# A change to a kernel

A Trainium2 kernel in raw Bass. Each change is traced through the code before it is run; then its result is given, and at the end why.

## The inputs

From the reference program:

~~~python
kernel_name = 'mk_dlrm_tower_d1_rec_r8_e1c05f'
~~~

The reference program's inputs, by name, type and shape:

~~~text
dense_ctx: float32 [2048, 16]
ids: int32 [2048, 40]
tbl_0: float32 [12500, 64]
tbl_1: float32 [1000, 64]
tbl_2: float32 [1250, 64]
tbl_3: float32 [1000, 64]
tbl_4: float32 [12500, 64]
tbl_5: float32 [12500, 64]
tbl_6: float32 [1250, 64]
tbl_7: float32 [1250, 64]
tbl_8: float32 [12500, 64]
tbl_9: float32 [1250, 64]
tbl_10: float32 [125000, 64]
tbl_11: float32 [125000, 64]
tbl_12: float32 [1000, 64]
tbl_13: float32 [12500, 64]
tbl_14: float32 [1250, 64]
tbl_15: float32 [12500, 64]
tbl_16: float32 [12500, 64]
tbl_17: float32 [12500, 64]
tbl_18: float32 [1000, 64]
tbl_19: float32 [12500, 64]
tbl_20: float32 [1250, 64]
tbl_21: float32 [12500, 64]
tbl_22: float32 [1250, 64]
tbl_23: float32 [1000, 64]
tbl_24: float32 [1000, 64]
tbl_25: float32 [12500, 64]
tbl_26: float32 [12500, 64]
tbl_27: float32 [12500, 64]
tbl_28: float32 [1000, 64]
tbl_29: float32 [1250, 64]
tbl_30: float32 [1000, 64]
tbl_31: float32 [1250, 64]
tbl_32: float32 [1000, 64]
tbl_33: float32 [12500, 64]
tbl_34: float32 [1250, 64]
tbl_35: float32 [1000, 64]
tbl_36: float32 [12500, 64]
tbl_37: float32 [1250, 64]
tbl_38: float32 [1250, 64]
tbl_39: float32 [1250, 64]
W_top1: float32 [796, 512]
b_top1: float32 [512]
W_top2: float32 [512, 256]
b_top2: float32 [256]
W_top3: float32 [256, 1]
L0_rec_param: float32 [64, 780, 64]
~~~

## The kernel

This version passes the check below.

~~~python
import numpy as np
import concourse.bass as bass
import concourse.mybir as mybir
FIELDS, E, BATCH, DENSE = 40, 64, 2048, 16
H1, H2 = 512, 256
P = 128
B = 512
CHUNKS = BATCH // B
ROWT = B // P
KP = FIELDS // 2
TILES = [(k, i) for k in range(KP) for i in range(2 * k + 1)]
NT = len(TILES)
NP = NT // 2
WT = 4
NW = NT // WT
ZT = 64
NZ = -(-NT // ZT)
LAST_ROWS_FREE = 8
G_SLOTS, Q_SLOTS, W_SLOTS, T_SLOTS, R_SLOTS = 10, 4, 5, 3, 6
SUMS = 2
LAG = 2
def pair_index(i, j):
    return i * FIELDS - i * (i + 1) // 2 + j - i - 1
def z_row(t, half):
    block, u = divmod(t, ZT)
    return block * P + 32 * (u % 4) + 2 * (u // 4) + half
EARLY_K = 4
EARLY_W = 4
def low_on_vector(g, first):
    return g % W_SLOTS in (1, 3) or first and g < 20
def prep_at(k):
    return (k * k - 12) // 2
def low_at(k):
    return min(prep_at(k) + 2, k * k // 2)
def build(nc, dense_t, ids, tables, w_tiles, w1, b1, w2, b2, w3, y):
    from contextlib import ExitStack
    f32, f32r, i32 = mybir.dt.float32, mybir.dt.float32r, mybir.dt.int32
    ALU, ACT = mybir.AluOpType, mybir.ActivationFunctionType
    with ExitStack() as ctx:
        def sb(name, shape, dt=f32):
            return ctx.enter_context(nc.sbuf_tensor(name, shape, dt))
        def sem(name):
            return ctx.enter_context(nc.semaphore(name))
        ids_all = sb("ids_all", [P, BATCH // P, FIELDS], i32)
        ids_early = sb("ids_early", [P, ROWT, FIELDS // 2], i32)
        ids_late = sb("ids_late", [P, ROWT, FIELDS // 2], i32)
        rows = sb("rows", [P, G_SLOTS, ROWT, 2 * E])
        ident = sb("ident", [P, 8 + P])
        ones = sb("ones", [P, 62])
        q = sb("q", [P, Q_SLOTS, B])
        p = sb("p", [P, FIELDS - 1, B], f32r)
        w_raw = sb("w_raw", [P, W_SLOTS, WT * P])
        w_hi = sb("w_hi", [P, W_SLOTS, WT * P], f32r)
        w_lo = sb("w_lo", [P, W_SLOTS, WT * P], f32r)
        product = sb("product", [P, R_SLOTS, 2, B])
        z = sb("z", [P, NZ, B])
        h1 = product[:, 0:H1 // P // 2, :, :].rearrange("p s h b -> p (s h) b")
        dense_sb = sb("dense_sb", [DENSE, B])
        w1_sb = sb("w1_sb", [P, NZ, H1])
        w2_sb = sb("w2_sb", [P, H1 // P, H2])
        w3_sb = sb("w3_sb", [P, H2 // P])
        b1_sb = sb("b1_sb", [P, H1 // P])
        b2_sb = sb("b2_sb", [P, H2 // P])
        h2 = z[:, 0:H2 // P, :]
        y_sb = sb("y_sb", [1, B])
        t_ps = ctx.enter_context(nc.psum_tensor("t_ps", [P, T_SLOTS, 2, B], f32))
        z_ps = ctx.enter_context(nc.psum_tensor("z_ps", [P, B], f32))
        x_ps = ctx.enter_context(nc.psum_tensor("x_ps", [P, B], f32))
        ids_in = sem("ids_in")
        early_ids_in = sem("early_ids_in")
        late_ids_in = sem("late_ids_in")
        layers_in = sem("layers_in")
        dense_in = sem("dense_in")
        y_out = sem("y_out")
        ident_ready = sem("ident_ready")
        ones_ready = sem("ones_ready")
        ids_ready = sem("ids_ready")
        lookups_begun = sem("lookups_begun")
        raw_in = [sem(f"raw_in{s}") for s in range(W_SLOTS)]
        w_ready = [sem(f"w_ready{s}") for s in range(W_SLOTS)]
        rows_in = [sem(f"rows_in{s}") for s in range(G_SLOTS)]
        x_ready = sem("x_ready")
        FREE_X, FREE_L = G_SLOTS, 2
        e_hi = sem("e_hi")
        e_ready = sem("e_ready")
        hi_ready = sem("hi_ready")
        t_ready = sem("t_ready")
        product_ready = sem("product_ready")
        summed = sem("summed")
        z_ready = sem("z_ready")
        layer_ps = sem("layer_ps")
        layer_sb = sem("layer_sb")
        PIECES = H1 // P + H2 // P + 1
        block = ctx.enter_context(nc.Block())
        def layer_bank(piece):
            return t_ps[:, piece // 2 % T_SLOTS, piece % 2, :]
        KW = NW // W_SLOTS
        @block.sync
        def _(sp):
            by_row = ids.rearrange("(t p) f -> p t f", p=P)
            sp.dma_start(ids_early[:], by_row[:, 0:ROWT, 0:FIELDS // 2]).then_inc(early_ids_in, 16)
            def load_granules(c, j, first=False):
                for s in range(W_SLOTS):
                    if not first:
                        sp.wait_ge(w_ready[s], c * KW + j)
                    col = j * (W_SLOTS * WT * P) + s * WT * P
                    for half in range(2):
                        sp.dma_start(w_raw[64 * half:64 * half + 64, s, :], w_tiles[:, bass.ds(col, WT * P)])\
                          .then_inc(raw_in[s], 16)
            load_granules(0, 0, True)
            sp.dma_start(ids_late[:], by_row[:, 0:ROWT, FIELDS // 2:FIELDS]).then_inc(late_ids_in, 16)
            with sp.Fori(1, KW // 2) as j:
                load_granules(0, j)
            sp.dma_start(ids_all[:], by_row).then_inc(ids_in, 16)
            sp.dma_start(w1_sb[:], w1).then_inc(layers_in, 16)
            sp.dma_start(b1_sb[:], b1).then_inc(layers_in, 16)
            sp.dma_start(w2_sb[:], w2).then_inc(layers_in, 16)
            sp.dma_start(b2_sb[:], b2).then_inc(layers_in, 16)
            sp.dma_start(w3_sb[:], w3).then_inc(layers_in, 16)
            with sp.Fori(KW // 2, KW) as j:
                load_granules(0, j)
            with sp.Fori(1, CHUNKS) as c:
                with sp.Fori(0, KW) as j:
                    load_granules(c, j)
        @block.gpsimd
        def _(pool):
            def copy_ids(c, late, nth):
                dst = ids_late if late else ids_early
                src = ids_all[:, bass.ds(c * ROWT, ROWT), (FIELDS // 2) * late:(FIELDS // 2) * (late + 1)]
                nc.gpsimd.tensor_copy(dst[:], src).then_inc(ids_ready, 1)
                pool.wait_ge(ids_ready, nth)
                pool.sem_inc(lookups_begun, 1)
            def lookup(c, k, m):
                t, h = divmod(m, 2)
                if m == 0:
                    pool.wait_ge(x_ready, c * KP + (k + 1))
                    pool.sem_inc(lookups_begun, 1)
                late, col = divmod(2 * k + h, FIELDS // 2)
                idx = (ids_late if late else ids_early)[:, t, col:col + 1]
                nc.gpsimd.indirect_dma_start(
                    rows[:, k % G_SLOTS, t, h * E:(h + 1) * E], None, tables[2 * k + h],
                    bass.IndirectOffsetOnAxis(idx, axis=0)).then_inc(rows_in[k % G_SLOTS], 16)
            def low_weights(c, g):
                s = g % W_SLOTS
                pool.wait_ge(hi_ready, c * NW + (g + 1))
                nc.gpsimd.tensor_tensor(w_lo[:, s, :], w_raw[:, s, :], w_hi[:, s, :].bitcast(f32),
                                        ALU.subtract).then_inc(w_ready[s], 1)
            def lookup_at(k, m, first):
                if first:
                    return 0 if k < 4 else max(k * k // 2 - 12, 4 * k - 15) if k < 9 else 7 * k - 36 + m
                return (k - KP // 2) * 10 + m if k >= KP // 2 else -1
            def chunk(c, first, last):
                for n in range(NP):
                    if first and n == lookup_at(KP // 2, 0, True):
                        pool.wait_ge(late_ids_in, 16)
                        pool.sem_inc(lookups_begun, 1)
                    if n == 0 and not first:
                        copy_ids(c, 1, c * 2)
                    if n == NP // 2 and not last:
                        if first:
                            pool.wait_ge(ids_in, 16)
                        copy_ids(c + 1, 0, c * 2 + 1)
                    for k in range(KP):
                        for m in range(2 * ROWT):
                            if lookup_at(k, m, first) == n:
                                lookup(c, k, m)
                            if k < KP // 2 and not last and NP // 2 + (8 if first else 10) * k + m == n:
                                lookup(c + 1, k, m)
                    for g in range(NW):
                        if not low_on_vector(g, first) and max(0, 2 * g - 5) == n:
                            low_weights(c, g)
            nc.gpsimd.memset(ident[:], 0.0).then_inc(ident_ready, 1)
            pool.wait_ge(ident_ready, 1)
            nc.gpsimd.affine_select(out=ident[:], in_=ident[:], compare_op=ALU.not_equal, fill=1.0, base=8,
                                    pattern=[[-1, 8 + P]], channel_multiplier=1).then_inc(ident_ready, 1)
            pool.wait_ge(ident_ready, 2)
            pool.wait_ge(early_ids_in, 16)
            pool.sem_inc(lookups_begun, 1)
            chunk(0, True, False)
            with pool.Fori(1, CHUNKS - 1) as c:
                chunk(c, False, False)
            chunk(CHUNKS - 1, False, True)
        @block.scalar
        def _(act):
            def high_parts(c, k):
                act.wait_ge(x_ready, c * KP + (FREE_X + k + 1))
                if k >= Q_SLOTS:
                    act.wait_ge(product_ready, c * NP + (k - Q_SLOTS + 1) ** 2 // 2 + 1)
                x = x_ps[:, :]
                nc.scalar.copy(p[0:64, 2 * k, :], x[0:64, :])
                if 2 * k + 1 < FIELDS - 1:
                    nc.scalar.copy(p[64:128, 2 * k + 1, :], x[64:128, :])
                nc.scalar.copy(q[:, k % Q_SLOTS, :], x).then_inc(e_hi, 1)
            def high_weights(c, g):
                s = g % W_SLOTS
                if g >= W_SLOTS:
                    act.wait_ge(t_ready, c * NP + 2 * (g - W_SLOTS) + 2)
                act.wait_ge(raw_in[s], c * (32 * KW) + 32 * (g // W_SLOTS + 1))
                nc.scalar.copy(w_hi[:, s, :], w_raw[:, s, :]).then_inc(hi_ready, 1)
            def keep_z(c, block_):
                act.wait_ge(summed, c * NP + min((block_ + 1) * ZT // 2, NP))
                nc.scalar.copy(z[:, block_, :], z_ps[:, :]).then_inc(z_ready, 1)
            def chunk(c, first, last):
                act.dma_start(dense_sb[:], dense_t[:, bass.ds(c * B, B)]).then_inc(dense_in, 16)
                for n in range(NP):
                    if n == NP // 2 and not first:
                        act.wait_ge(y_out, c * 16)
                    for k in range(EARLY_K, KP):
                        if prep_at(k) == n:
                            high_parts(c, k)
                    for g in range(EARLY_W, NW):
                        if max(0, 2 * g - 6) == n:
                            high_weights(c, g)
                    for blk in range(NZ - 1):
                        if (blk + 1) * ZT // 2 + LAG == n:
                            keep_z(c, blk)
                keep_z(c, NZ - 1)
                if not last:
                    for g in range(EARLY_W):
                        high_weights(c + 1, g)
                act.wait_ge(layers_in, 80)
                for m in range(H1 // P):
                    if not last:
                        high_parts(c + 1, m)
                    act.wait_ge(layer_ps, c * PIECES + (m + 1))
                    nc.scalar.activation(h1[:, m, :], layer_bank(m), ACT.Relu, bias=b1_sb[:, m:m + 1])\
                      .then_inc(layer_sb, 1)
                for m in range(H2 // P):
                    act.wait_ge(layer_ps, c * PIECES + (H1 // P + m + 1))
                    nc.scalar.activation(h2[:, m, :], layer_bank(H1 // P + m), ACT.Relu, bias=b2_sb[:, m:m + 1])\
                      .then_inc(layer_sb, 1)
                act.wait_ge(layer_ps, c * PIECES + PIECES)
                nc.scalar.copy(y_sb[:], layer_bank(PIECES - 1)[0:1, :]).then_inc(layer_sb, 1)
                act.wait_ge(layer_sb, c * PIECES + (FREE_L + PIECES))
                act.dma_start(y[:, bass.ds(c * B, B)], y_sb[:]).then_inc(y_out, 16)
            act.sem_inc(layer_sb, FREE_L)
            for g in range(EARLY_W):
                high_weights(0, g)
            for k in range(EARLY_K):
                high_parts(0, k)
            chunk(0, True, False)
            with act.Fori(1, CHUNKS - 1) as c:
                chunk(c, False, False)
            chunk(CHUNKS - 1, False, True)
            act.wait_ge(y_out, CHUNKS * 16)
        @block.vector
        def _(dve):
            def low_parts(c, k):
                dve.wait_ge(e_hi, c * KP + (k + 1))
                x = x_ps[:, :]
                last = nc.vector.tensor_tensor(p[64:128, 2 * k, :], x[0:64, :], p[0:64, 2 * k, :].bitcast(f32),
                                               ALU.subtract)
                if 2 * k + 1 < FIELDS - 1:
                    last = nc.vector.tensor_tensor(p[0:64, 2 * k + 1, :], x[64:128, :],
                                                   p[64:128, 2 * k + 1, :].bitcast(f32), ALU.subtract)
                last.then_inc(e_ready, 1)
            def low_weights(c, g):
                s = g % W_SLOTS
                dve.wait_ge(hi_ready, c * NW + (g + 1))
                nc.vector.tensor_tensor(w_lo[:, s, :], w_raw[:, s, :], w_hi[:, s, :].bitcast(f32),
                                        ALU.subtract).then_inc(w_ready[s], 1)
            def products(c, n):
                k0, k1 = TILES[2 * n][0], TILES[2 * n + 1][0]
                if n >= R_SLOTS:
                    dve.wait_ge(summed, c * NP + (n - R_SLOTS + 1))
                dve.wait_ge(t_ready, c * NP + (n + 1))
                out, t = product[:, n % R_SLOTS, :, :], t_ps[:, n % T_SLOTS, :, :]
                if k0 == k1:
                    both = q[:, k0 % Q_SLOTS:k0 % Q_SLOTS + 1, :].to_broadcast([P, 2, B])
                    nc.vector.tensor_tensor(out, t, both, ALU.mult).then_inc(product_ready, 1)
                else:
                    nc.vector.tensor_tensor(out[:, 0, :], t[:, 0, :], q[:, k0 % Q_SLOTS, :], ALU.mult)
                    nc.vector.tensor_tensor(out[:, 1, :], t[:, 1, :], q[:, k1 % Q_SLOTS, :], ALU.mult)\
                      .then_inc(product_ready, 1)
            nc.vector.memset(ones[:], 0.0).then_inc(ones_ready, 1)
            dve.wait_ge(ones_ready, 1)
            nc.vector.memset(ones[0:64, 30:31], 1.0).then_inc(ones_ready, 1)
            nc.vector.memset(ones[64:128, 31:32], 1.0).then_inc(ones_ready, 1)
            def chunk(c, first, last):
                for n in range(NP):
                    for k in range(EARLY_K, KP):
                        if low_at(k) == n:
                            low_parts(c, k)
                    for g in range(NW):
                        if low_on_vector(g, first) and max(0, 2 * g - 5) == n:
                            low_weights(c, g)
                    products(c, n)
                if not last:
                    for k in range(EARLY_K):
                        low_parts(c + 1, k)
            for k in range(EARLY_K):
                low_parts(0, k)
            chunk(0, True, False)
            with dve.Fori(1, CHUNKS - 1) as c:
                chunk(c, False, False)
            chunk(CHUNKS - 1, False, True)
        @block.tensor
        def _(pe):
            def transpose_rows(c, k):
                if k >= 1:
                    pe.wait_ge(e_ready, c * KP + k)
                pe.wait_ge(rows_in[k % G_SLOTS],
                           c * (KP // G_SLOTS * 128) + 128 * (k // G_SLOTS + 1))
                for t in range(ROWT):
                    last = nc.tensor.transpose(x_ps[:, t * P:(t + 1) * P],
                                               rows[:, k % G_SLOTS, t, :], ident[:, 8:8 + P])
                last.then_inc(x_ready, 1)
            def multiply(c, n):
                g = 2 * n // WT
                if 2 * n % WT == 0:
                    pe.wait_ge(w_ready[g % W_SLOTS], c * KW + (g // W_SLOTS + 1))
                if n >= T_SLOTS:
                    pe.wait_ge(product_ready, c * NP + (n - T_SLOTS + 1))
                for h in range(2):
                    k, i = TILES[2 * n + h]
                    if i == 0:
                        pe.wait_ge(e_ready, c * KP + (k + 1))
                    w = slice((2 * n + h) % WT * P, ((2 * n + h) % WT + 1) * P)
                    nc.tensor.matmul(t_ps[:, n % T_SLOTS, h, :], w_lo[:, g % W_SLOTS, w], p[:, i, :],
                                     start=True, stop=False)
                    last = nc.tensor.matmul(t_ps[:, n % T_SLOTS, h, :], w_hi[:, g % W_SLOTS, w], p[:, i, :],
                                            start=False, stop=True)
                last.then_inc(t_ready, 1)
            def sum_features(c, n):
                if 2 * n == (NZ - 1) * ZT:
                    pe.wait_ge(dense_in, c * 16 + 16)
                pe.wait_ge(product_ready, c * NP + (n + 1))
                for h in range(2):
                    blk, u = divmod(2 * n + h, ZT)
                    group, s = u % 4, u // 4
                    if u == 0 and blk >= 1:
                        pe.wait_ge(z_ready, c * NZ + blk)
                    last_of_group = min(ZT, NT - blk * ZT) // 4 - 1
                    last = nc.tensor.matmul(z_ps[32 * group:32 * group + 32, :],
                                            ones[:, 30 - 2 * s:62 - 2 * s], product[:, n % R_SLOTS, h, :],
                                            start=(s == 0), stop=(s == last_of_group))
                    if blk == NZ - 1 and u == 0:
                        nc.tensor.matmul(z_ps[0:32, :], ident[0:DENSE, 0:32], dense_sb[:, :],
                                         start=False, stop=False)
                last.then_inc(summed, 1)
            def layer(c, first_piece, pieces, weights, x, kt, early):
                for m in range(pieces):
                    piece = first_piece + m
                    if early:
                        transpose_rows(c + 1, m)
                    for j in range(kt):
                        if first_piece > 0 and m == 0:
                            pe.wait_ge(layer_sb, c * PIECES + (FREE_L + first_piece - kt + j + 1))
                        last = nc.tensor.matmul(layer_bank(piece), weights[:, j, m * P:(m + 1) * P],
                                                x[:, j, :], start=(j == 0), stop=(j == kt - 1))
                    last.then_inc(layer_ps, 1)
            pe.sem_inc(x_ready, FREE_X)
            pe.wait_ge(ident_ready, 2)
            pe.wait_ge(ones_ready, 3)
            def chunk(c, last):
                pe.wait_ge(layer_sb, c * PIECES + FREE_L)
                for n in range(NP):
                    for k in range(EARLY_K, KP):
                        if prep_at(k) == n:
                            transpose_rows(c, k)
                    multiply(c, n)
                    if (n - LAG + 1) % SUMS == 0 and n - LAG + 1 >= SUMS:
                        for s in range(n - LAG + 1 - SUMS, n - LAG + 1):
                            sum_features(c, s)
                for n in range((NP - LAG) // SUMS * SUMS, NP):
                    sum_features(c, n)
                pe.wait_ge(layers_in, 80)
                pe.wait_ge(z_ready, c * NZ + NZ)
                layer(c, 0, H1 // P, w1_sb, z, NZ, not last)
                layer(c, H1 // P, H2 // P, w2_sb, h1, H1 // P, False)
                for j in range(H2 // P):
                    pe.wait_ge(layer_sb, c * PIECES + (FREE_L + PIECES - H2 // P + j))
                    mm = nc.tensor.matmul(layer_bank(PIECES - 1)[0:1, :], w3_sb[:, j:j + 1], h2[:, j, :],
                                          start=(j == 0), stop=(j == H2 // P - 1))
                mm.then_inc(layer_ps, 1)
            for k in range(EARLY_K):
                transpose_rows(0, k)
            with pe.Fori(0, CHUNKS - 1) as c:
                chunk(c, False)
            chunk(CHUNKS - 1, True)
def kernel(**inputs):
    import concourse.bacc as bacc
    from concourse.bass_utils import run_bass_kernel_spmd
    a = {n: np.asarray(v) for n, v in inputs.items()}
    param = a["L0_rec_param"]
    w_tiles = np.zeros((E, NT, 2, E), param.dtype)
    w1 = np.zeros((NZ * P, H1), a["W_top1"].dtype)
    for t, (k, i) in enumerate(TILES):
        for half in range(2):
            if i < 2 * k + half:
                w_tiles[:, t, half] = param[:, pair_index(i, 2 * k + half)].T
                w1[z_row(t, half)] = a["W_top1"][pair_index(i, 2 * k + half)]
    at = (NZ - 1) * P + LAST_ROWS_FREE
    w1[at:at + DENSE] = a["W_top1"][FIELDS * (FIELDS - 1) // 2:]
    def by_partition(x):
        return np.ascontiguousarray(x.reshape(-1, P, x.shape[-1]).transpose(1, 0, 2))
    arrays = {
        "dense_t": np.ascontiguousarray(a["dense_ctx"].T),
        "ids": np.ascontiguousarray(a["ids"]),
        "w_tiles": w_tiles.reshape(E, NT * P),
        "w1": by_partition(w1),
        "b1": np.ascontiguousarray(a["b_top1"].reshape(-1, P).T),
        "w2": by_partition(a["W_top2"]),
        "b2": np.ascontiguousarray(a["b_top2"].reshape(-1, P).T),
        "w3": np.ascontiguousarray(a["W_top3"].reshape(-1, P).T),
    }
    for f in range(FIELDS):
        arrays[f"tbl_{f}"] = np.ascontiguousarray(a[f"tbl_{f}"])
    nc = bacc.Bacc("TRN2", target_bir_lowering=False, num_devices=1)
    d = {n: nc.dram_tensor(n, v.shape, mybir.dt.from_np(v.dtype), kind="ExternalInput").ap()
         for n, v in arrays.items()}
    y = nc.dram_tensor("y", (1, BATCH), mybir.dt.float32, kind="ExternalOutput").ap()
    build(nc, d["dense_t"], d["ids"], [d[f"tbl_{f}"] for f in range(FIELDS)], d["w_tiles"],
          d["w1"], d["b1"], d["w2"], d["b2"], d["w3"], y)
    r = run_bass_kernel_spmd(nc, [arrays], core_ids=[0])
    return r.results[0]["y"].reshape(BATCH, 1)
~~~

## The check

Each version is built for the chip and then run in the instruction-level simulator with its race detector on. The run must end, and the outputs must be finite and agree with the reference within bounds. A version can fail by a data race, a semaphore race, a deadlock, NaN or inf, wrong values, a read of memory that it has not written, or a refusal by the build. The simulator fills memory that was never written with NaN and refuses most reads of bytes that still belong to an earlier tile. The race detector takes semaphore waits and drains, with what follows from them, as order. Queue order serves between TensorE's matmuls and transposes, except in the row-tile case below; on another engine it does not order a compute instruction's write after an earlier compute instruction's read, whatever the distance. It also counts as data races, when nothing orders them, two engines on one PSUM bank and 32-partition quadrant, reads included; two matmuls from different row tiles of one tiling mode into one bank and quadrant; and two Pool instructions in which different Q7 cores both read or both write the same 16 partitions, the cores being counted from each operand's start partition. A wait on an engine's compute instruction covers its earlier compute instructions. Most reads of SBUF or PSUM bytes last written under another tensor's name are refused, padding included.

## Change 1, to the kernel above

~~~diff
--- before.py
+++ after.py
@@ -147,7 +147,7 @@
                                         ALU.subtract).then_inc(w_ready[s], 1)
             def lookup_at(k, m, first):
                 if first:
-                    return 0 if k < 4 else max(k * k // 2 - 12, 4 * k - 15) if k < 9 else 7 * k - 36 + m
+                    return 0 if k < 4 else max(0, k * k // 2 - 12) if k < 6 else 5 * k - 24 + m * 5 // 8
                 return (k - KP // 2) * 10 + m if k >= KP // 2 else -1
             def chunk(c, first, last):
                 for n in range(NP):
~~~

### Trace

1. The diff has one hunk. In `lookup_at`, for the `first` chunk only, k=4 and 5 change from n=1 and 5 to `max(0, k*k//2-12)`. For k≥6 the value becomes `5*k-24+m*5//8`. It moves Pool's `indirect_dma_start` calls into `rows` slots, their `x_ready` waits, their `rows_in` increments, and the `late_ids_in` wait keyed to `lookup_at(KP // 2, 0, True)`. No shape, buffer or count is touched directly.

2. Values: KP=20, NP=200, m=0..7. k=4 gives max(0,-4)=0 and k=5 gives max(0,0)=0. `m*5//8` yields 0,0,1,1,2,3,3,4. k=6 covers n=6..10, k=7 11..15, k=9 21..25, k=10 26..30, k=12 36..40 and k=19 71..75. Each value is an integer in 0..199, so every (k,m) matches exactly one n. m=0 comes first for each k, and ranges of neighbouring k never overlap. The total stays 8 DMAs per k, so `rows_in` still gains 128 per slot use.

3. Are the late ids in place before they are read? Fields 20 and up start at k=10, m=0, n=26. The test `n == lookup_at(KP // 2, 0, True)` is also 26 and stands ahead of the lookup loops in that iteration, so `pool.wait_ge(late_ids_in, 16)` precedes the read. SP issues `ids_late` after `load_granules(0, 0, True)`, which has no waits. That read is ordered, and nothing can hold the wait for ever.

4. Could a slot be overwritten too early? For k=10, slot 0, `pool.wait_ge(x_ready, c*KP + (k+1))` asks for 11. `pe.sem_inc(x_ready, FREE_X)` supplies 10 and transpose 0 the eleventh. k=14 asks for 15, meaning transpose 4; k=19 asks for 20, meaning transpose 9. The slot's previous reader has therefore finished before the new DMAs go out, whatever n is. The wait sits at m=0, ahead of the other seven.

5. Does `rows_in` mix generations? PE waits for 128 at k<10 and 256 at k≥10. Increments 129 onward for slot 0 come from lookups behind x_ready≥11, which follows the PE wait for 128. The full count is always the sum of all eight DMAs. No partial count can satisfy a wait.

6. Deadlock by asking too early: Pool at n=71 blocks until transpose 9, which PE issues at prep_at(9)=(81-12)//2=34. To get there PE needs weights up to g=16 (multiply 33). In the first chunk `low_on_vector` gives every g<20 to Vector, so none comes from Pool. It also needs rows up to k=9, which Pool issued by n=25. For k=14 at n=46 the need is transpose 4, prep_at 2. ACT and DVE work up to n=34 needs only those same rows and SP granules. No cycle arises.

7. Deadlock by being late: k=6 ends at 10 against prep_at 12, and k=7 at 15 against 18. k=8 ends at 20 against 26, k=10 at 30 against 44, and k=19 at 75 against 174. Pool's first `low_weights` is g=20 at n=35, waiting for hi_ready 21. ACT's `high_weights` 20 is at n=34, after `high_parts` 9, whose rows are issued. Pool waits on nothing through k=9. At n=35, the last k=11 lookups precede g=20, needing only transpose 1, done before PE's chunk. Progress holds.

8. Index reuse: `copy_ids(c + 1, 0, ...)` at n=100 overwrites `ids_early`, read by lookup DMAs k≤9. Does something order it? `lookup(0,19,0)` at n=71 waited for x_ready≥20, so transpose 9 ran after `rows_in` for every k≤9 reached its full count. The DMA page of the Trainium skill says the full increment means the data has landed; thus those index reads are over. The wait previously sat at 97 and is still ahead of 100.

9. Second half of chunk 0: `lookup(1,0,0)` at n=100 needs x_ready≥21, transpose 10 (PE n=44). Chunk 0's k=19 now finishes at 75 instead of interleaving, which shares no slot with 0. `ids_late` is rewritten at chunk 1, n=0, behind `lookup(1,9,0)` at n=172 with x_ready≥30, transpose 19. `ids_in` at n=100 needs SP past granule j=9, requiring w_ready through g=44, at Pool n=83. All hold.

10. Pressure on the software queue: lookups ahead of transposes stay capped at ten slots of eight, as the x_ready waits bound them. The riskiest move is the earlier wait for k=19 at n=71, closed by `low_on_vector`'s `first and g < 20` and by transpose 9 at PE n=34. The forecast is a pass.

Verdict before the run: it passes the check (chance of passing: 95 in 100).

### Result

The version passed the check.

## Why change 1 passed

A near version deadlocked:

~~~text
DeadlockException: Deadlock detected!
simulate(): machine quiescent with 23 timeline(s) still parked — deadlock:
  core 0 I-11018: parked on SemWait { wait: SyncWait { sync_type: semaphore, id: 119, ant_name: Some("w_ready4"), wait_mode: sem_ge_reg, wait_value: None, wait_reg: Some("SP_SP___fori_64_i_snap_67") }, receive_overhead_ns: 0 }
  core 0 I-2328: parked on SemWait { wait: SyncWait { sync_type: semaphore, id: 130, ant_name: Some("x_ready"), wait_mode: sem_ge_imm, wait_value: Some(15), wait_reg: None }, receive_overhead_ns: 4 }
[cut]
~~~

From that version to this one:

~~~diff
--- before.py
+++ after.py
@@ -148,5 +148,5 @@
             def lookup_at(k, m, first):
                 if first:
-                    return 0 if k < 4 else k * k // 2 - 12 if k < 6 else 5 * k - 24 + m * 5 // 8
+                    return 0 if k < 4 else max(0, k * k // 2 - 12) if k < 6 else 5 * k - 24 + m * 5 // 8
                 return (k - KP // 2) * 10 + m if k >= KP // 2 else -1
             def chunk(c, first, last):
~~~

The place most easily broken is k=4 in the `first` chunk, where `k * k // 2 - 12` is 8-12=-4. In the `first` chunk, `chunk` issues its own lookups only where `lookup_at(k, m, first) == n`, with n in 0..199. `max(0, ...)` turns -4 into 0, so all eight DMAs for k=4 are issued.

In the near version -4 matches no n, so `rows_in[4]` stays at 0. PE stops in `transpose_rows(0, 4)` at n=2, waiting for 128, and x_ready stays at 10+4=14. The message's `x_ready` wait for 15 fits ACT's `high_parts(0, 4)`, which asks for `FREE_X + k + 1`. Pool's k=14 lookup asks for 15 too, but sits at n=46, behind `low_weights(0, 20)` at n=35, which needs hi_ready 21; so ACT is the likely owner. DVE then blocks in `products(0, 2)` before g=4 at n=3, w_ready[4] stays 0, and SP parks on `w_ready4`.

The other moved lookups hold: each (k,m) matches one n, and k≥10 reuses a slot behind the `x_ready` wait. The rule comes from the code: an emission index outside the loop range, where no other place in the code issues the instruction, drops the instruction that a later wait counts on.

On a chip. No chip run of this version is shown, and a pass in the simulator leaves that open.

The trace in hindsight. The forecast was right. Step 2 decided it: k=4 gives max(0,-4)=0 and every (k,m) matches exactly one n, so each slot use gains its 128.

Step 2 is false at "ranges of neighbouring k never overlap": k=0 to 5 all fall on n=0, where the k loop in `chunk` keeps their order, and only from k=6 on are the ranges disjoint. The conclusion is unaffected.

Step 7 is false at "Pool waits on nothing through k=9". `lookup` waits on `x_ready` for k+1, 1 to 10, at each m=0, and Pool also waits for `early_ids_in`. The `x_ready` waits are met by PE's unconditional `pe.sem_inc(x_ready, FREE_X)`, so the conclusion stands.

Step 10 ranked k=19 as the riskiest move; the near version shows it was the clamp at k=4. The pass settles, for the simulator, the doubts about earlier waits and id reuse.

To carry over. When a formula schedules instructions by equality with a loop index, evaluate it at every boundary key and confirm that the value falls inside the loop range or that another place in the code issues the instruction, since otherwise a negative value silently drops increments that later waits need.
